# A change to a kernel

A Trainium2 kernel in raw Bass. Each change is traced through the code before it is run; then its result is given, and at the end why.

## The kernel

This version passes the check below. Parts that the changes do not touch are left out, as marked.

~~~python
import math
from contextlib import ExitStack
import concourse.bass as bass
from concourse import mybir
FP32 = mybir.dt.float32
FP16 = mybir.dt.float16
I32 = mybir.dt.int32
ALU = mybir.AluOpType
ACT = mybir.ActivationFunctionType
AX = mybir.AxisListType
ds = bass.ds
P = 128
# ... lines 13 to 16 left out
BANK = 512
# ... lines 18 to 24 left out
WINDOW = 64
MASKED = -1e30
SLOTS = 128
# ... lines 28 to 41 left out
    def tensor(self, pe):
        pass
# ... lines 44 to 49 left out
class Constants(Beside):
    def __init__(self, nc, S, held, x, rel_emb, bucket_onehot):
        self.S, self.x, self.rel_emb, self.bucket_onehot = S, x, rel_emb, bucket_onehot
        sem = nc.alloc_semaphore
# ... lines 54 to 69 left out
    def gpsimd(self, pool):
# ... lines 71 to 73 left out
        pool.affine_select(out=ident[:, :], in_=ident[:, :], compare_op=ALU.not_equal, fill=1.0,
                           base=0, pattern=[[-1, P]], channel_multiplier=1).then_inc(self.ident_ready, 1)
    def tensor(self, pe):
        pe.wait_ge(self.got_emb, 32)
        for c in range(4):
            pe.matmul(self.bias_ps[:, c, :], self.emb[:, :], self.onehot[:, c * BANK:(c + 1) * BANK],
                      start=True, stop=True).then_inc(self.vec_ready, 1)
        pe.wait_ge(self.ident_ready, 1)
# ... lines 82 to 89 left out
def normalize(nc, S, name, out_T=None, gamma=None, beta=None, src=None, dst=None, beside=None):
    src = S.X if src is None else src
    dst = S.XN if dst is None else dst
    stats_done, aggregated, eps_added, rooted, inverted, normed, turned, copied = S.norm_sems
    calls, turned_calls = S.norm_calls
    S.norm_calls = (calls + 1, turned_calls + (out_T is not None))
    PER = 4
    groups = TILES // PER
    with ExitStack() as held:
# ... lines 99 to 113 left out
        def _(dve):
            def statistics(g):
# ... lines 116 to 123 left out
                dve.tensor_scalar(var[:, tiles], mv[:, tiles, 1], LN_EPS, None, ALU.add).then_inc(eps_added, 1)
            def scale(g):
                tiles = slice(PER * g, PER * g + PER)
                dve.wait_ge(rooted, groups * calls + g + 1)
                dve.reciprocal(rstd[:, tiles], std[:, tiles]).then_inc(inverted, 1)
                dve.wait_ge(inverted, groups * calls + g + 1)
                for i in range(PER * g, PER * g + PER):
                    dve.tensor_scalar(dst[:, i, :], src[:, i, :], mv[:, i, 0:1], rstd[:, i:i + 1],
                                      ALU.subtract, ALU.mult).then_inc(normed, 1)
# ... lines 133 to 139 left out
        def _(act):
# ... lines 141 to 145 left out
            if out_T is not None:
                for g in range(groups):
                    act.wait_ge(turned, TILES * turned_calls + PER * (g + 1))
                    cols = out_T[g]
                    if gamma is None:
                        act.activation(cols, ps[:, g, :], ACT.Copy).then_inc(copied, 1)
# ... lines 152 to 161 left out
def bias_attention(nc, S, Wq, Wkv, Wo, bo, gate_w):
    KB = SEQ // P
    TILE_STEPS = TPB
    UNITS = L0_PAIRS * BATCH
    STEPS = UNITS * TILE_STEPS
    LOOK, RING = 2, 3
    PER_GROUP, GROUP_RING, FLAT_RING = 2, 3, 2
# ... lines 169 to 172 left out
    PROJ, V_PARTS, OUT_PARTS = 4, 2, 2
    COPIES = PROJ + V_PARTS
    sem = nc.alloc_semaphore
# ... lines 176 to 184 left out
    with ExitStack() as held:
# ... lines 186 to 193 left out
        inv = held.enter_context(nc.sbuf_tensor("row_inv", [P, RING, 2], FP32))
# ... lines 195 to 202 left out
        out_ps = held.enter_context(nc.psum_tensor("out_ps", [P, BANK], FP32))
        proj = held.enter_context(nc.psum_tensor("proj", [P, BANK], FP32))
# ... lines 205 to 213 left out
        def _(sp):
            def load(pair):
# ... lines 216 to 219 left out
                for h in range(2):
                    sp.dma_start(table[:, parity, h, :],
                                 toeplitz_rows(S.bias_vec, 2 * pair + h)).then_inc(tables_in[parity], 16)
            def move(G):
# ... lines 224 to 226 left out
                for src in range(QUADS):
                    for dst in range(QUADS):
                        sp.dma_start(probsT1[dst * BLOCK:(dst + 1) * BLOCK, G % GROUP_RING, :, src, :],
                                     flat[src * BLOCK:(src + 1) * BLOCK, G % FLAT_RING, :, dst, :]).then_inc(moved[G % 2], 16)
# ... lines 231 to 236 left out
            for G in range(GROUPS):
                move(G)
                pair, part = divmod(G, BATCH * TILE_STEPS // PER_GROUP)
                if part == 0 and 0 < pair < L0_PAIRS - 1:
                    sp.wait_ge(biased, 2 * TILE_STEPS * BATCH * pair)
                    load(pair + 1)
        @block.tensor
        def _(pe):
            def qk(m):
                u, t = divmod(m, TILE_STEPS)
                b = u % BATCH
                if t == 0:
                    pe.wait_ge(proj_copied, COPIES * u + PROJ)
# ... lines 250 to 264 left out
            def project(u, n):
                which, half = divmod(n, 2)
                b, parity = u % BATCH, (u // BATCH) % 2
                if n == 0:
                    pe.wait_ge(weights_in[parity], 48 * (u // 4 + 1))
                if u > 0:
                    bank_free(u, n)
                if which == 1:
                    tokens = S.XT[:, b * SEQ + half * BANK:b * SEQ + (half + 1) * BANK]
                else:
                    tokens = backwards(S.XT, b * SEQ + SEQ - 1 - half * BANK, BANK)
                pe.matmul(product(u, n), W[:, parity, which, :], tokens, start=True, stop=True).then_inc(projected, 1)
            def project_v(u, part):
                b, parity = u % BATCH, (u // BATCH) % 2
                if u > 0:
                    bank_free(u, PROJ + part)
                dst = product(u, PROJ + part)
                for n in range(KB // V_PARTS):
                    lo = b * SEQ + (KB // V_PARTS * part + n) * P
                    last = pe.matmul(dst[:, n * P:(n + 1) * P], S.XT[:, lo:lo + P], W[:, parity, 2, :],
                                     start=True, stop=True)
                last.then_inc(projected, 1)
# ... lines 287 to 350 left out
        def _(dve):
            def bias_max(m, h):
# ... lines 353 to 360 left out
                dve.tensor_tensor_reduce(probs[:, m % RING, h, :], scores[:, h, :], table[:, parity, h, t * P:t * P + SEQ],
                                         -1.0, 3e38, ALU.add, ALU.min, neg_max[:, m % RING, h:h + 1]).then_inc(biased, 1)
            def invert_sum(m, h):
                dve.wait_ge(exp_done, 2 * m + h + 1)
                dve.reciprocal(inv[:, m % RING, h:h + 1], sums[:, m % RING, h:h + 1]).then_inc(sums_inverted, 1)
# ... lines 366 to 372 left out
            def store_half(n):
# ... lines 374 to 376 left out
                dve.tensor_copy(OT[:, b, hi - BANK:hi], backwards(out_ps, BANK - 1, BANK)).then_inc(half_stored, 1)
            def add_out(u, part):
# ... lines 379 to 383 left out
                dve.tensor_tensor(rows, rows, proj[:, :], ALU.add).then_inc(out_added, 1)
# ... lines 385 to 409 left out
        def _(pool):
            pool.wait_ge(bo_in, 16)
            pool.tensor_tensor(S.X[:, :, :], S.X[:, :, :], bo_rows[:, None, :].broadcast_to([P, TILES, DIM]),
                               ALU.add).then_inc(bo_added, 1)
            for m in range(STEPS):
                for h in range(2):
                    pool.wait_ge(sums_inverted, 2 * m + h + 1)
                    pool.tensor_tensor(probs[:, m % RING, h, :], probs[:, m % RING, h, :],
                                       inv[:, m % RING, h:h + 1].broadcast_to([P, SEQ]), ALU.mult).then_inc(probs_scaled, 1)
        @block.scalar
        def _(act):
            def exponent(m, h):
                act.wait_ge(biased, 2 * m + h + 1)
                if m >= RING:
                    act.wait_ge(sums_inverted, 2 * (m - RING) + h + 1)
                act.activation(probs[:, m % RING, h, :], probs[:, m % RING, h, :], ACT.Exp, bias=neg_max[:, m % RING, h:h + 1],
                               scale=-1.0, accum_out=sums[:, m % RING, h:h + 1]).then_inc(exp_done, 1)
            def copy_turned(m):
# ... lines 428 to 431 left out
                act.activation(probsT0[:, G % GROUP_RING, :, s * P:(s + 1) * P],
                               turned[:, :].rearrange("p (a b) -> p a b", b=P), ACT.Copy).then_inc(turned_copied, 1)
            def copy_projection(u, n):
                b = u % BATCH
                act.wait_ge(projected, COPIES * u + n + 1)
                if n < PROJ:
                    which, half = divmod(n, 2)
                    cols = (qT, kT)[which][:, b, half * BANK:(half + 1) * BANK]
                    act.activation(cols, product(u, n), ACT.Copy,
                                   scale=DH ** -0.5 if which == 0 else 1.0).then_inc(proj_copied, 1)
                else:
                    lo = KB // V_PARTS * (n - PROJ)
                    if n == PROJ and u >= BATCH:
                        act.wait_ge(pv_done, (u - 1) * TILE_STEPS // PER_GROUP)
                    act.activation(v[:, b, lo:lo + KB // V_PARTS, :].rearrange("p a b -> p (a b)"),
                                   product(u, n), ACT.Copy).then_inc(proj_copied, 1)
# ... lines 448 to 460 left out
def experts(nc, S, w1, w2, w3):
# ... lines 462 to 464 left out
    sem = nc.alloc_semaphore
    logits_ready = sem("logits_ready")
    chain, shifted, exped, weights_ready = sem("router_chain"), sem("router_shifted"), sem("router_exp"), sem("router_done")
# ... lines 468 to 470 left out
    with ExitStack() as held:
        logits = held.enter_context(nc.sbuf_tensor("logits", [P, TILES, EXPERTS], FP32))
        top = held.enter_context(nc.sbuf_tensor("route_max", [P, TILES], FP32))
        shift = held.enter_context(nc.sbuf_tensor("route_shift", [P, TILES, EXPERTS], FP32))
        expd = held.enter_context(nc.sbuf_tensor("route_exp", [P, TILES, EXPERTS], FP32))
        total = held.enter_context(nc.sbuf_tensor("route_sum", [P, TILES], FP32))
        inv = held.enter_context(nc.sbuf_tensor("route_inv", [P, TILES], FP32))
# ... lines 478 to 541 left out
        def _(act):
            act.wait_ge(shifted, 1)
# ... lines 544 to 557 left out
        def _(dve):
            links = [0]
            def link(ins):
                links[0] += 1
                ins.then_inc(chain, 1)
                dve.wait_ge(chain, links[0])
# ... lines 564 to 566 left out
            dve.tensor_tensor(shift[:, :, :], logits[:, :, :], top[:, :, None].broadcast_to([P, TILES, EXPERTS]),
                              ALU.subtract).then_inc(shifted, 1)
            dve.wait_ge(exped, 1)
            link(dve.tensor_reduce(total[:, :], expd[:, :, :], AX.X, ALU.add))
            link(dve.reciprocal(inv[:, :], total[:, :]))
            link(dve.tensor_tensor(prob[:, :, :], expd[:, :, :], inv[:, :, None].broadcast_to([P, TILES, EXPERTS]), ALU.mult))
# ... lines 573 to 580 left out
            link(dve.tensor_reduce(rank[:, :, :], beaten[:, :, :, :], AX.X, ALU.add))
            link(dve.scalar_tensor_tensor(weight[:, :, :], rank[:, :, :], 2.0, prob[:, :, :], ALU.is_lt, ALU.mult))
            def gate(k, j, half):
# ... lines 584 to 586 left out
                dve.tensor_tensor(hidden[:, j % 2, half, :], silu[:, half, :], hidden_ps[:, half, 1, :],
                                  ALU.mult).then_inc(gated, 1)
            def add(k, j, e):
# ... lines 590 to 592 left out
                for t in range(4):
                    i = 4 * (j % CHUNKS) + t
                    ins = dve.scalar_tensor_tensor(S.X[:, i, :], y_ps[:, j % 2, t * P:(t + 1) * P],
                                                   weight[:, i, ds(e, 1)], S.X[:, i, :], ALU.mult, ALU.add)
                ins.then_inc(added, 1)
            def steps(k0, e0, last_loop):
                for j in range(PER_LOOP):
# ... lines 600 to 602 left out
                    add(k0 + j, j, e0 + j // CHUNKS)
# ... lines 604 to 608 left out
def window_attention(nc, S):
    R = S.route
    EARLY = 4
    HP, TP = 2, 4
    PAD = WINDOW
    KW, PADDED = P + 2 * PAD, SEQ + 2 * PAD
# ... lines 615 to 617 left out
    LOOK, AHEAD, RING = 3, 2, 4
    PROJ = 4
    V_PARTS = [range(0, 2), range(2, 4), range(4, 6), range(6, VB)]
    NV = len(V_PARTS)
    sem = nc.alloc_semaphore
    projected, proj_copied = sem("l_projected"), sem("l_proj_copied")
    v_ready, v_copied, padded = sem("l_v_ready"), sem("l_v_copied"), sem("l_padded")
# ... lines 625 to 629 left out
    DESCENT = {s: EARLY + s for s in range(len(R.temps) - 1 - EARLY)}
    FIRST_CHOICE = len(DESCENT) + 1
    CHOICE = {FIRST_CHOICE + n: n for n in range(R.ROUNDS) if FIRST_CHOICE + n < STEPS}
    with ExitStack() as held:
# ... lines 634 to 642 left out
        inv = held.enter_context(nc.sbuf_tensor("l_inv", [P, RING, HP, 2], FP32))
# ... lines 644 to 646 left out
        out_ps = held.enter_context(nc.psum_tensor("l_out_ps", [P, BANK], FP32))
        sum_ps = held.enter_context(nc.psum_tensor("cd_sum_ps", [P, BANK], FP32))
        proj = held.enter_context(nc.psum_tensor("l_proj", [P, BANK], FP32))
        v_ps = held.enter_context(nc.psum_tensor("l_v_ps", [P, BANK], FP32))
        block = held.enter_context(nc.Block())
        PARTS = [(n // 2, n % 2) for n in range(PROJ)]
        FIRST_PROJ = [scores[:, 0, :], scores[:, 1, :], turned[:, 0, :], turned[:, 1, :]]
        W = S.light_qkv
# ... lines 655 to 662 stand in the diff
            sp.dma_start(S.score_dram.rearrange("r (j c) -> (r j) c", c=R.SUB), R.e[:, :]).then_inc(R.hops, 16)
            sp.wait_ge(R.hops, R.SCORE_OUT)
            sp.dma_start(R.score4[:, :], S.score_dram).then_inc(R.hops, 16)
            sp.dma_start(R.left[:, 0, :], S.score_dram).then_inc(R.hops, 16)
        @block.gpsimd
        def _(pool):
            pool.memset(masks[:, :, :], 0.0).then_inc(masks_zeroed, 1)
            for b in range(2):
# ... lines 671 to 673 left out
            pool.affine_select(out=masks[:, :, :], in_=masks[:, :, :], compare_op=ALU.is_ge, fill=MASKED, base=0,
                               pattern=[[0, 3], [1, KW]], channel_multiplier=-1).then_inc(mask_link, 1)
            pool.wait_ge(mask_link, 1)
            pool.affine_select(out=masks[:, :, :], in_=masks[:, :, :], compare_op=ALU.is_ge, fill=MASKED,
                               base=2 * WINDOW, pattern=[[0, 3], [-1, KW]], channel_multiplier=1).then_inc(mask_link, 1)
# ... lines 679 to 681 left out
            for s in range(STEPS):
# ... lines 683 to 685 left out
                pool.tensor_tensor(probs_n[:, s % RING, :, :, :].rearrange("p h t k -> p (h t) k"),
                                   probs[:, s % RING, :, :, :].rearrange("p h t k -> p (h t) k"),
                                   inv[:, s % RING, :, :].rearrange("p h t -> p (h t)")[:, :, None].broadcast_to([P, HP * 2, KW]),
                                   ALU.mult).then_inc(scaled, 1)
        @block.tensor
        def _(pe):
            def qk(s):
                u, tp = s // TP, s % TP
                b = u % BATCH
                if tp == 0:
                    pe.wait_ge(proj_copied, PROJ * (u + 1))
# ... lines 697 to 702 left out
                                         qT[h * DH:(h + 1) * DH, b, qt * P:(qt + 1) * P],
                                         kT[h * DH:(h + 1) * DH, b, qt * P:qt * P + KW], start=True, stop=True)
                last.then_inc(scores_ready, 1)
            def project(u, n):
                which, half = PARTS[n]
                pair, b = u // BATCH, u % BATCH
                if n == 0 and u == 0:
                    pe.wait_ge(R.qkv_in, 48)
# ... lines 711 to 725 stand in the diff
                pe.wait_ge(scaled, s + 1)
                if s >= 1:
                    pe.wait_ge(turned_copied, s)
                for h in range(HP):
                    for t in range(2):
                        for kb in range(2):
                            n = 2 * t + kb
                            last = pe.transpose(turned[:, h, n * P:(n + 1) * P],
                                                probs_n[:, s % RING, h, t, kb * P:(kb + 1) * P], S.ident[:, :])
                last.then_inc(turned_ready, 1)
            def pv(s):
# ... lines 737 to 739 left out
                if tp == 0:
                    pe.wait_ge(v_copied, NV * (u + 1))
                if s >= 1:
                    pe.wait_ge(stored, s)
                for t in range(2):
                    qt = 2 * tp + t
                    for kb in range(2):
                        for h in range(HP):
                            last = pe.matmul(out_ps[h * DH:(h + 1) * DH, t * P:(t + 1) * P],
                                             v[:, b, qt + kb, h * DH:(h + 1) * DH], probsT[:, s % 2, h, t, kb, :],
                                             start=kb == 0, stop=kb == 1)
                last.then_inc(pv_done, 1)
            def sum_exponentials(n):
                pe.wait_ge(R.expd, n + 1)
                pe.matmul(sum_ps[:, 0:1], R.same_row[:, :], R.part[:, :], start=True, stop=True).then_inc(R.summed, 1)
# ... lines 755 to 782 stand in the diff
        @block.vector
        def _(dve):
            def mask_max(s):
                tp = s % TP
                dve.wait_ge(scores_ready, s + 1)
                if s >= RING:
                    dve.wait_ge(exp_done, s - RING + 1)
                dve.nop(nofuse=True)
                for h in range(HP):
                    for t in range(2):
                        qt = 2 * tp + t
                        m = 1 if qt == 0 else 2 if qt == TPB - 1 else 0
                        ins = dve.tensor_tensor_reduce(neg[:, s % RING, h, t, :], scores[:, h, t * KW:(t + 1) * KW],
                                                       masks[:, m, :], -1.0, 3e38, ALU.add, ALU.min,
                                                       neg_max[:, s % RING, h, t:t + 1])
                ins.then_inc(masked, 1)
            def invert(s):
# ... lines 800 to 802 left out
                dve.reciprocal(inv[:, s % RING, :, :], sums[:, s % RING, :, :]).then_inc(inverted, 1)
            def store(s):
                u, tp = s // TP, s % TP
                pair, b = u // BATCH, u % BATCH
                dve.wait_ge(pv_done, s + 1)
                cols = b * SEQ + tp * 2 * P
                dve.tensor_copy(S.OTL[:, pair, cols:cols + 2 * P], out_ps[:, 0:2 * P]).then_inc(stored, 1)
            links = [0]
            def link(ins):
                links[0] += 1
                ins.then_inc(R.chain, 1)
                dve.wait_ge(R.chain, links[0])
# ... lines 815 to 836 stand in the diff
                dve.nop(nofuse=True)
                dve.match_replace(R.left[:, (n + 1) % 2, :], R.best8[:, :], R.left[:, n % 2, :], -1.0).then_inc(R.chosen8, 1)
                dve.wait_ge(R.chosen8, 2 * n + 2)
                dve.nop(nofuse=True)
            start_descent()
            for n in range(EARLY):
                descend(n)
            dve.wait_ge(masks_ready, 2)
            for s in range(LOOK):
                mask_max(s)
            for s in range(AHEAD):
                invert(s)
            for s in range(STEPS):
                if s in DESCENT:
                    descend(DESCENT[s])
                if s + LOOK < STEPS:
                    mask_max(s + LOOK)
# ... lines 854 to 857 left out
                if s + AHEAD < STEPS:
                    invert(s + AHEAD)
# ... lines 860 to 863 left out
        def _(act):
            def exponent(s):
                act.wait_ge(masked, s + 1)
                if s >= RING:
                    act.wait_ge(scaled, s - RING + 1)
                    act.wait_ge(inverted, s - RING + 1)
                for h in range(HP):
                    for t in range(2):
                        ins = act.activation(probs[:, s % RING, h, t, :], neg[:, s % RING, h, t, :], ACT.Exp,
                                             bias=neg_max[:, s % RING, h, t:t + 1], scale=-1.0,
                                             accum_out=sums[:, s % RING, h, t:t + 1])
                ins.then_inc(exp_done, 1)
            def copy_turned(s):
# ... lines 877 to 879 left out
                act.activation(probsT[:, s % 2, :, :, :, :].rearrange("p h t a b -> p (h t a b)"),
                               turned[:, :, :].rearrange("p h n -> p (h n)"), ACT.Copy).then_inc(turned_copied, 1)
            def copy_projection(u, n):
                which, half = PARTS[n]
                b = u % BATCH
                act.wait_ge(projected, PROJ * u + n + 1)
                lo = half * BANK
                if which == 0:
                    ins = act.activation(qT[:, b, lo:lo + BANK], product(u, n), ACT.Copy, scale=DH ** -0.5)
                else:
                    ins = act.activation(kT[:, b, PAD + lo:PAD + lo + BANK], product(u, n), ACT.Copy)
                ins.then_inc(proj_copied, 1)
            def copy_v(u, part):
                act.wait_ge(v_ready, NV * u + part + 1)
                kbs = V_PARTS[part]
                act.activation(v[:, u % BATCH, kbs[0]:kbs[-1] + 1, :].rearrange("p a b -> p (a b)"),
                               v_ps[:, 0:len(kbs) * P], ACT.Copy).then_inc(v_copied, 1)
            def exponentials(n):
                act.wait_ge(R.shifted, n + 1)
                if n + 1 < len(R.temps):
# ... lines 900 to 924 stand in the diff
                    copy_projection((PROJ + s + LOOK) // PROJ, (s + LOOK) % PROJ)
                if u + 1 < UNITS:
                    copy_v(u + 1, tp)
class Combine(Beside):
    def __init__(self, nc, S, held):
        self.S = S
        self.out_ready, self.added = nc.alloc_semaphore("c_out_ready"), nc.alloc_semaphore("c_added")
        self.ps = held.enter_context(nc.psum_tensor("c_ps", [P, 4, BANK], FP32))
    def tensor(self, pe):
        for i in range(TILES):
            b, t = i // TPB, i % TPB
            pe.matmul(self.ps[:, i // 4, (i % 4) * P:(i % 4 + 1) * P], self.S.slotT[:, b, t * P:(t + 1) * P],
                      self.S.heavy[:, b, :], start=True, stop=True).then_inc(self.out_ready, 1)
    def before_group(self, dve, g):
        dve.wait_ge(self.out_ready, 4 * g + 4)
        rows = self.S.X[:, 4 * g:4 * g + 4, :].rearrange("p a b -> p (a b)")
        dve.tensor_tensor(rows, rows, self.ps[:, g, :], ALU.add).then_inc(self.added, 1)
        dve.wait_ge(self.added, g + 1)
class Route:
    ROWS, SUB = 4, 32
    ROUNDS = SLOTS // 8
    LOGK = math.log(SLOTS * 9.0 / 8.0)
    S_OUT, S_IN, SCORE_OUT, SCORE_IN, RANK_OUT, RANK_IN = 16, 48, 64, 96, 112, 144
    def __init__(self, nc, held):
        cur, self.temps = 4.0, []
        for _ in range(20):
            self.temps.append(max(cur, 0.03))
            cur = max(cur * 0.7, 0.03)
        self.temps.append(cur)
        sem = nc.alloc_semaphore
# ... lines 955 to 991 stand in the diff
        sem = nc.alloc_semaphore
        self.tok_in, self.s_ready, self.s_copied = sem("tok_in"), sem("s_ready"), sem("s_copied")
        self.blocks_ready, self.blocks_copied = sem("blocks_ready"), sem("blocks_copied")
        self.own_link, self.gb_in = sem("own_link"), sem("ln_gb_in")
        self.toks = held.enter_context(nc.sbuf_tensor("toks", [P, 2], FP32))
        self.s_rows = held.enter_context(nc.sbuf_tensor("s_rows", [2, TOKENS], FP32))
        self.s_ps = held.enter_context(nc.psum_tensor("s_ps", [2, 3, BANK], FP32))
        self.blocks_ps = held.enter_context(nc.psum_tensor("blocks_ps", [P, BANK], FP32))
    def sync(self, sp):
        R, S, a = self.S.route, self.S, self.a
# ... lines 1002 to 1013 left out
        sp.dma_start(R.s[:, :], S.s_dram.rearrange("r (j c) -> (r j) c", c=R.SUB)).then_inc(R.hops, 16)
        sp.dma_start(R.s4[:, :], S.s_dram.rearrange("r (b n) -> (r b) n", b=BATCH)).then_inc(R.hops, 16)
    def gpsimd(self, pool):
        R = self.S.route
        for b in range(BATCH):
            for side in (0, SEQ + WINDOW):
                pool.memset(self.S.XLT[:, b, side:side + WINDOW], 0.0).then_inc(R.edges_zeroed, 1)
        pool.memset(R.own4[:, :], 1.0).then_inc(self.own_link, 1)
        pool.wait_ge(self.own_link, 1)
        pool.affine_select(out=R.own4[:, :], in_=R.own4[:, :], compare_op=ALU.is_ge, fill=0.0, base=0,
                           pattern=[[1, P]], channel_multiplier=-R.SUB).then_inc(self.own_link, 1)
        pool.wait_ge(self.own_link, 2)
        pool.affine_select(out=R.own4[:, :], in_=R.own4[:, :], compare_op=ALU.is_ge, fill=0.0, base=R.SUB - 1,
                           pattern=[[-1, P]], channel_multiplier=R.SUB).then_inc(R.own_ready, 1)
    def tensor(self, pe):
        R, S = self.S.route, self.S
        pe.wait_ge(self.tok_in, 32)
        for c in range(4):
            if c == 3:
                pe.wait_ge(self.s_copied, 1)
            pe.matmul(self.s_ps[:, c % 3, :], self.toks[:, :], S.XT[:, c * BANK:(c + 1) * BANK],
                      start=True, stop=True).then_inc(self.s_ready, 1)
        pe.wait_ge(R.own_ready, 1)
        pe.matmul(self.blocks_ps[:, 0:P], R.own4[:, :], R.own4[:, :], start=True, stop=True).then_inc(self.blocks_ready, 1)
    def vector(self, dve):
        R = self.S.route
# ... lines 1040 to 1046 left out
def route_slots(nc, S, a):
    R = S.route
    ROWS = R.ROWS
    sem = nc.alloc_semaphore
    hops, chain, iota_ready, ranked = R.hops, sem("slots_chain"), sem("iota_ready"), sem("ranked")
# ... lines 1052 to 1054 left out
    with ExitStack() as held:
# ... lines 1056 to 1067 left out
        light_ps = held.enter_context(nc.psum_tensor("light_ps", [P, TILES // 4, BANK], FP32))
# ... lines 1069 to 1083 left out
        def _(pool):
            pool.memset(ones4[:, :], 1.0).then_inc(iota_ready, 1)
            pool.iota(number[:, :], pattern=[[1, SLOTS]], base=1, channel_multiplier=0,
                      allow_small_or_imprecise_dtypes=True).then_inc(iota_ready, 1)
            pool.iota(slot_of_p[:, :], pattern=[[1, 1]], base=1, channel_multiplier=1,
                      allow_small_or_imprecise_dtypes=True).then_inc(iota_ready, 1)
            pool.wait_ge(null_in, 16)
            pool.affine_select(out=null_rows[:, :, :], in_=null_row[:, None, :].broadcast_to([ROWS, BATCH, DIM]),
                               compare_op=ALU.is_equal, fill=0.0, base=0, pattern=[[-1, BATCH], [0, DIM]],
                               channel_multiplier=1).then_inc(null_ready, 1)
        @block.tensor
        def _(pe):
            def project_light(g):
                for i in range(4 * g, 4 * g + 4):
                    b, t = i // TPB, i % TPB
                    dst = light_ps[:, g, (i % 4) * P:(i % 4 + 1) * P]
                    for pair in range(L1_PAIRS):
                        pe.matmul(dst, S.OTL[:, pair, i * P:(i + 1) * P], R.light_wo[:, pair, :], start=pair == 0,
# ... lines 1102 to 1117 left out
        def _(dve):
            links = [0]
            def link(ins):
                links[0] += 1
                ins.then_inc(chain, 1)
                dve.wait_ge(chain, links[0])
# ... lines 1124 to 1128 left out
            dve.tensor_tensor(slot4[:, :], place[:, :], chosen[:, :], ALU.mult).then_inc(ranked, 1)
            dve.tensor_tensor(gain[:, 1, :], R.score4[:, :], gain[:, 0, :], ALU.add).then_inc(ranked, 1)
# ... lines 1131 to 1138 left out
            def add_light(g):
                dve.wait_ge(light_ready, g + 1)
                rows = S.X[:, 4 * g:4 * g + 4, :].rearrange("p a b -> p (a b)")
                dve.tensor_tensor(rows, rows, light_ps[:, g, :], ALU.add).then_inc(light_added, 1)
# ... lines 1143 to 1149 left out
def routed_attention(nc, S, a):
    ROWS, KEYS = 4, SLOTS + 1
# ... lines 1152 to 1154 left out
    sem = nc.alloc_semaphore
    w_in, picked, picked_copied = sem("h_in"), sem("h_picked"), sem("h_picked_copied")
    kvw_turned, kvw_copied, chain, nv_ready = sem("kvw_turned"), sem("kvw_copied"), sem("h_chain"), sem("null_v_ready")
# ... lines 1158 to 1163 left out
    with ExitStack() as held:
# ... lines 1165 to 1186 left out
        top = held.enter_context(nc.sbuf_tensor("h_top", [P, L1_HEADS], FP32))
# ... lines 1188 to 1190 left out
        inv = held.enter_context(nc.sbuf_tensor("h_inv", [P, L1_HEADS], FP32))
# ... lines 1192 to 1310 left out
        def _(act):
            act.wait_ge(kvw_turned, 1)
            for half in range(2):
                act.activation(kvwT[:, 4 * half:4 * half + 4, :].rearrange("p a b -> p (a b)"), ps[:, 4 + half, :],
                               ACT.Copy).then_inc(kvw_copied, 1)
# ... lines 1316 to 1320 left out
            for b in range(BATCH):
                act.wait_ge(qk_turned, b + 1)
                act.activation(qT[:, b, :, :].rearrange("p a b -> p (a b)"), ps[:, 3, :], ACT.Copy).then_inc(qk_copied, 1)
                act.activation(kT[:, b, :, 0:SLOTS], ps[:, 4, :].rearrange("p (a b) -> p a b", b=P),
                               ACT.Copy).then_inc(qk_copied, 1)
# ... lines 1326 to 1330 left out
            def copy_probs(b):
# ... lines 1332 to 1334 left out
                for n in range(2):
                    act.activation(pT[:, 4 * n:4 * n + 4, :].rearrange("p a b -> p (a b)"), ps[:, 5 + n, :],
                                   ACT.Copy).then_inc(p_copied, 1)
                act.activation(p_nullT[:, :], ps[0:L1_HEADS, 7, 0:P], ACT.Copy).then_inc(p_copied, 1)
            def copy_output(b):
# ... lines 1340 to 1342 left out
                act.activation(o[:, :], ps[:, OUT_BANK[b], :], ACT.Copy).then_inc(o_copied, 1)
            def copy_turned_output(b):
# ... lines 1345 to 1347 left out
                act.activation(oT[:, :, :].rearrange("p a b -> p (a b)"), ps[:, OUT_T_BANK[b], :], ACT.Copy).then_inc(o_turned_copied, 1)
# ... lines 1349 to 1357 left out
        def _(dve):
            links = [0]
            def link(ins):
                links[0] += 1
                ins.then_inc(chain, 1)
                dve.wait_ge(chain, links[0])
# ... lines 1364 to 1369 left out
            dve.tensor_reduce(ssq[:, :], sq[:, :, :], AX.X, ALU.add).then_inc(squared, 1)
# ... lines 1371 to 1373 left out
            for row in range(ROWS):
                dve.tensor_scalar(xs[:, row, :], got[:, row, 0:DIM], rnorm[:, row:row + 1], DIM ** 0.5,
                                  ALU.mult, ALU.mult).then_inc(normed, 1)
# ... lines 1377 to 1408 left out
            for b in range(BATCH):
# ... lines 1410 to 1424 left out
                dve.tensor_tensor(pr[:, :, :], ex[:, :, :], inv[:, :, None].broadcast_to([P, L1_HEADS, KEYS]),
                                  ALU.mult).then_inc(p_ready, 1)
            for b in range(BATCH):
                dve.wait_ge(y_ready, b + 1)
                dve.tensor_scalar(S.heavy[:, b, :], ps[:, Y_BANK[b], 0:DIM], got[:, b, DIM + 2 * ROPE:DIM + 2 * ROPE + 1], None,
                                  ALU.mult).then_inc(y_done, 1)
def fp4_scale_and_round(dve, link, first_wait, work, src):
    top, inv, y, expo, scale, magic, rounded = work
    shape = [src.shape[0], src.shape[1], 16]
    link(dve.tensor_reduce(top, src, AX.X, ALU.max, apply_absolute_value=True))
# ... lines 1435 to 1442 left out
class Fp4Weights:
# ... lines 1444 to 1449 left out
        sem = nc.alloc_semaphore
        self.loaded, self.chain, self.rounded, self.unshifted, self.done = (
            sem("fw_in"), sem("fw_chain"), sem("fw_rounded"), sem("fw_unshifted"), sem("fw_done"))
# ... lines 1453 to 1462 left out
    def jobs(self):
        for j, (raw, out) in enumerate(((self.gate_up_raw[:, :, :, :].rearrange("p a b c -> p (a b c)"),
# ... lines 1465 to 1467 left out
            y, expo, magic, value = [w[0:rows, n, 0:cols].rearrange("p (b n) -> p b n", n=16)
# ... lines 1469 to 1475 left out
    def vector(self, dve):
        links = [0]
        def link(ins):
            links[0] += 1
            ins.then_inc(self.chain, 1)
            dve.wait_ge(self.chain, links[0])
        dve.wait_ge(self.loaded, 48)
        for raw, out, rows, cols, work in self.jobs():
            fp4_scale_and_round(dve, link, lambda: None, work, raw.rearrange("p (b n) -> p b n", n=16)).then_inc(self.rounded, 1)
    def gpsimd(self, pool):
        for j, (raw, out, rows, cols, work) in enumerate(self.jobs()):
            scales, shift, value = work[4:]
            pool.wait_ge(self.rounded, j + 1)
            pool.tensor_tensor(value, value, shift, ALU.subtract).then_inc(self.unshifted, 1)
            pool.wait_ge(self.unshifted, j + 1)
            pool.tensor_tensor(out.rearrange("p (b n) -> p b n", n=16), value,
                               scales[:, :, None].broadcast_to([rows, cols // 16, 16]), ALU.mult).then_inc(self.done, 1)
def fp4_ffn(nc, S, out):
# ... lines 1494 to 1504 left out
    sem = nc.alloc_semaphore
    chain, rounded_ready, unshifted, rounded_done = sem("f_chain"), sem("f_rounded"), sem("f_unshifted"), sem("f_job_done")
# ... lines 1507 to 1509 left out
    with ExitStack() as held:
# ... lines 1511 to 1515 left out
        magic = held.enter_context(nc.sbuf_tensor("f_magic", [P, 2, COLS], FP32))
# ... lines 1517 to 1530 left out
        def work(rows, cols, ring):
# ... lines 1532 to 1657 left out
        def _(pool):
            def finish(j, rows, cols, ring, dst):
                top, inv, y, expo, scales, shift, value = work(rows, cols, ring)
# ... lines 1661 to 1677 left out
        def _(dve):
            def begin(j, rows, cols, ring, src):
                step = [0]
                def link(ins):
                    step[0] += 1
                    ins.then_inc(chain, 1)
                    dve.wait_ge(chain, LINKS * j + step[0])
# ... lines 1685 to 1694 left out
            def add(g, ring):
# ... lines 1696 to 1719 left out
        S.fp4_weights = Fp4Weights(nc, kept, a["L1_ffn_w_gate"], a["L1_ffn_w_up"], a["L1_ffn_w_down"])
# ... lines 1721 to 1728 left out
        S.XN = S.src[:, :, 0:DIM]
        normalize(nc, S, "ln2", chunks(S.XT))
        S.route = Route(nc, held)
        with (nc.sbuf_tensor("XLT", [P, BATCH, SEQ + 2 * WINDOW], FP32) as S.XLT,
              nc.sbuf_tensor("light_qkv", [P, 3 * L1_HEADS * DH], FP32) as S.light_qkv):
# ... lines 1734 to 1742 left out
        S.XN = S.XT[:, :].rearrange("p (i d) -> p i d", d=DIM)
        normalize(nc, S, "ln3", beside=lambda stack: Combine(nc, S, stack))
def program(nc, a, out):
    S = Shared()
    S.X = nc.alloc_sbuf_tensor("X", [P, TILES, DIM], FP32)
    S.XT = nc.alloc_sbuf_tensor("XT", [P, TOKENS], FP32)
    S.ident = nc.alloc_sbuf_tensor("ident", [P, P], FP32)
    S.gateT = nc.alloc_sbuf_tensor("gateT", [P, EXPERTS], FP32)
    S.wo_in, S.gate_in = nc.alloc_semaphore("wo_in"), nc.alloc_semaphore("gate_in")
    S.s_dram = nc.dram_tensor("s_dram", [2, TOKENS], FP32, kind="Internal").ap()
    S.score_dram = nc.dram_tensor("score_dram", [4, SEQ], FP32, kind="Internal").ap()
    S.rank_dram = nc.dram_tensor("rank_dram", [4, SEQ], FP32, kind="Internal").ap()
    S.bias_vec = nc.dram_tensor("bias_vec", [L0_HEADS, 2 * SEQ], FP32, kind="Internal").ap()
    S.norm_sems = [nc.alloc_semaphore(f"norm_{n}") for n in
                   ("stats", "aggregated", "eps_added", "rooted", "inverted", "normed", "turned", "copied")]
    S.norm_calls = (0, 0)
# ... lines 1759 to 1782 left out
~~~

## The check

Each version is built for the chip and then run in the instruction-level simulator with its race detector on. The run must end, and the outputs must be finite and agree with the reference within bounds. A version can fail by a data race, a semaphore race, a deadlock, NaN or inf, wrong values, a read of memory that it has not written, or a refusal by the build. The simulator fills memory that was never written with NaN and refuses most reads of bytes that still belong to an earlier tile.

## Change 1, to the kernel above

~~~diff
--- before.py
+++ after.py
@@ -655,8 +655,11 @@
         def weights(which, pair):
             lo = which * L1_HEADS * DH + pair * P
             return W[:, lo:lo + P]
+        FIRST_V = [v_ps, proj, out_ps, v_ps]
         def product(u, n):
             return FIRST_PROJ[n] if u == 0 else proj[:, :]
+        def v_product(u, part):
+            return FIRST_V[part] if u == 0 else v_ps
         @block.sync
         def _(sp):
             sp.wait_ge(R.scored, 1)
@@ -711,15 +714,19 @@
                     pe.wait_ge(R.edges_zeroed, 2 * BATCH)
                 if u > 0:
                     pe.wait_ge(proj_copied, PROJ * u + n)
+                if u == 1 and n == 0:
+                    pe.wait_ge(v_copied, 2)
                 lo = PAD + half * BANK
                 pe.matmul(product(u, n), weights(which, pair), S.XLT[:, b, lo:lo + BANK],
                           start=True, stop=True).then_inc(projected, 1)
             def project_v(u, part):
                 pair, b = u // BATCH, u % BATCH
-                if NV * u + part > 0:
+                if u > 0:
                     pe.wait_ge(v_copied, NV * u + part)
+                elif part == NV - 1:
+                    pe.wait_ge(v_copied, 1)
                 for n, kb in enumerate(V_PARTS[part]):
-                    last = pe.matmul(v_ps[:, n * P:(n + 1) * P], S.XLT[:, b, kb * P:(kb + 1) * P], weights(2, pair),
+                    last = pe.matmul(v_product(u, part)[:, n * P:(n + 1) * P], S.XLT[:, b, kb * P:(kb + 1) * P], weights(2, pair),
                                      start=True, stop=True)
                 last.then_inc(v_ready, 1)
             def turn_probs(s):
@@ -755,28 +762,33 @@
             pe.wait_ge(padded, 4)
             pe.wait_ge(R.max_reduced, 1)
             pe.matmul(sum_ps[:, 0:1], R.own4[:, :], R.smax4[:, :], start=True, stop=True).then_inc(R.max_spread, 1)
-            pe.wait_ge(R.chain, 2)
-            for n in range(PROJ):
+            pe.wait_ge(R.chain, 1)
+            project(0, 0)
+            sum_exponentials(0)
+            for n in range(1, 3):
                 project(0, n)
-                if n % 2 == 1:
-                    sum_exponentials(n // 2)
-            for part in range(NV):
+            sum_exponentials(1)
+            project(0, 3)
+            for part in range(2):
                 project_v(0, part)
-                if part % 2 == 1:
-                    sum_exponentials(2 + part // 2)
-            for n in range(LOOK):
-                project(1, n)
+            sum_exponentials(2)
+            for part in range(2, NV):
+                project_v(0, part)
+            project(1, 0)
+            sum_exponentials(3)
             for s in range(LOOK):
                 qk(s)
+                if s + 1 < LOOK:
+                    project(1, s + 1)
             for s in range(STEPS):
                 u, tp = s // TP, s % TP
+                if s in DESCENT:
+                    sum_exponentials(DESCENT[s])
                 turn_probs(s)
                 if PROJ + s + LOOK < PROJ * UNITS:
                     project((PROJ + s + LOOK) // PROJ, (s + LOOK) % PROJ)
                 if u + 1 < UNITS:
                     project_v(u + 1, tp)
-                if s in DESCENT:
-                    sum_exponentials(DESCENT[s])
                 if s + LOOK < STEPS:
                     qk(s + LOOK)
                 pv(s)
@@ -815,22 +827,23 @@
             def start_descent():
                 dve.wait_ge(R.hops, R.S_IN)
                 dve.tensor_reduce(R.smax4[:, :], R.s4[:, :], AX.X, ALU.max).then_inc(R.max_reduced, 1)
-                link(dve.memset(R.m[:, :], 0.0))
+                dve.memset(R.c[:, :], -R.temps[0] * R.LOGK)
                 dve.memset(R.w[:, :], 0.0).then_inc(R.shifted, 1)
                 dve.wait_ge(R.max_spread, 1)
                 link(dve.tensor_copy(R.smax[:, :], sum_ps[:, 0:1]))
             def descend(n):
-                temp = R.temps[n]
-                dve.tensor_scalar(R.c[:, :], R.m[:, :], -1.0, temp * R.LOGK, ALU.mult, ALU.add)
-                dve.wait_ge(R.summed, n + 1)
-                add_scaled_log(dve, link, R.log, R.a[:, :], sum_ps[:, 0:1], -temp, R.c[:, :])
+                dve.wait_ge(R.logged, n + 1)
+                if n > 0:
+                    dve.wait_ge(R.chain, links[0])
+                link(dve.scalar_tensor_tensor(R.neg_a[:, :], R.log[:, :], R.temps[n], R.c[:, :], ALU.mult, ALU.add))
                 if n + 2 < len(R.temps):
-                    dve.tensor_scalar(R.relu[:, :], R.s[:, :], R.a[:, :], 0.0, ALU.add, ALU.max)
-                    link(dve.scalar_tensor_tensor(R.m[:, :], R.a[:, :], -1.0, R.smax[:, :], ALU.mult, ALU.min))
-                    dve.scalar_tensor_tensor(R.w[:, :], R.s[:, :], R.m[:, :], R.relu[:, :], ALU.subtract,
-                                             ALU.subtract).then_inc(R.shifted, 1)
+                    link(dve.tensor_scalar(R.m[:, :], R.neg_a[:, :], R.smax[:, :], None, ALU.min))
+                    dve.tensor_scalar(R.w[:, :], R.s[:, :], R.neg_a[:, :], R.m[:, :], ALU.min,
+                                      ALU.subtract).then_inc(R.shifted, 1)
+                    dve.tensor_scalar(R.c[:, :], R.m[:, :], -R.temps[n + 1] * R.LOGK, None, ALU.add).then_inc(R.chain, 1)
+                    links[0] += 1
                 else:
-                    dve.tensor_scalar(R.w[:, :], R.s[:, :], R.a[:, :], 0.0, ALU.add, ALU.min).then_inc(R.shifted, 1)
+                    dve.tensor_scalar(R.w[:, :], R.s[:, :], R.neg_a[:, :], 0.0, ALU.subtract, ALU.min).then_inc(R.shifted, 1)
             def choose8(n):
                 dve.max(R.best8[:, :], R.left[:, n % 2, :]).then_inc(R.chosen8, 1)
                 dve.wait_ge(R.chosen8, 2 * n + 1)
@@ -900,25 +913,35 @@
                     act.activation(R.e[:, :], R.w[:, :], ACT.Exp, scale=1.0 / R.temps[n], accum_out=R.part[:, :]).then_inc(R.expd, 1)
                 else:
                     act.activation(R.e[:, :], R.w[:, :], ACT.Exp, scale=1.0 / R.temps[n]).then_inc(R.scored, 1)
+            def logarithm(n):
+                act.wait_ge(R.summed, n + 1)
+                act.activation(R.log[:, :], sum_ps[:, 0:1], ACT.Ln).then_inc(R.logged, 1)
+            exponentials(0)
             for n in range(PROJ):
+                copy_projection(0, n)
                 if n % 2 == 0:
-                    exponentials(n // 2)
-                copy_projection(0, n)
-            for part in range(NV):
-                if part % 2 == 0:
-                    exponentials(2 + part // 2)
+                    logarithm(n // 2)
+                else:
+                    exponentials(n // 2 + 1)
+            for part in range(2):
                 copy_v(0, part)
-            for n in range(LOOK):
+            logarithm(2)
+            copy_v(0, 2)
+            exponentials(3)
+            copy_v(0, 3)
+            copy_projection(1, 0)
+            logarithm(3)
+            for n in range(1, LOOK):
                 copy_projection(1, n)
-            for s in range(AHEAD):
-                exponent(s)
+                exponent(n - 1)
+            exponentials(EARLY)
             for s in range(STEPS):
                 u, tp = s // TP, s % TP
                 if s in DESCENT:
-                    exponentials(DESCENT[s])
-                elif s == len(DESCENT):
-                    exponentials(len(R.temps) - 1)
+                    logarithm(DESCENT[s])
                 copy_turned(s)
+                if s in DESCENT:
+                    exponentials(DESCENT[s] + 1)
                 if s + AHEAD < STEPS:
                     exponent(s + AHEAD)
                 if PROJ + s + LOOK < PROJ * UNITS:
@@ -955,37 +978,21 @@
         self.hops, self.chain = sem("route_hops"), sem("route_chain")
         self.own_ready, self.max_reduced, self.max_spread = sem("own4_ready"), sem("row_max"), sem("row_max_spread")
         self.shifted, self.expd, self.summed, self.scored = sem("cd_shifted"), sem("cd_exp"), sem("cd_summed"), sem("cd_scored")
+        self.logged = sem("cd_logged")
         self.chosen8 = sem("route_chosen8")
         def tensor(name, *shape):
             return held.enter_context(nc.sbuf_tensor(name, list(shape), FP32))
         self.s4, self.s = tensor("s4", self.ROWS, SEQ), tensor("s128", P, self.SUB)
         self.own4, self.same_row = tensor("own4", self.ROWS, P), tensor("same_row", P, P)
         self.smax4, self.smax = tensor("smax4", self.ROWS, 1), tensor("smax", P, 1)
-        self.a, self.m, self.c = tensor("cd_a", P, 1), tensor("cd_m", P, 1), tensor("cd_c", P, 1)
-        self.relu, self.w, self.e = tensor("cd_relu", P, self.SUB), tensor("cd_w", P, self.SUB), tensor("cd_e", P, self.SUB)
-        self.part, self.log = tensor("cd_part", P, 1), tensor("cd_log", P, 8)
+        self.neg_a, self.m, self.c = tensor("cd_neg_a", P, 1), tensor("cd_m", P, 1), tensor("cd_c", P, 1)
+        self.w, self.e = tensor("cd_w", P, self.SUB), tensor("cd_e", P, self.SUB)
+        self.part, self.log = tensor("cd_part", P, 1), tensor("cd_log", P, 1)
         self.score4, self.left = tensor("score4", self.ROWS, SEQ), tensor("left4", self.ROWS, 2, SEQ)
         self.best8 = tensor("best8", self.ROWS, 8)
         self.light_wo, self.wo_in = tensor("light_wo", P, L1_PAIRS, DIM), sem("light_wo_in")
         self.qkv_in = sem("light_qkv_in")
         self.edges_zeroed = sem("light_edges_zeroed")
-def add_scaled_log(dve, link, work, dst, value, factor, base):
-    k, m, above, below, v, v2, series = [work[:, n:n + 1] for n in range(7)]
-    bits = value.bitcast(I32)
-    link(dve.tensor_scalar(m.bitcast(I32), bits, 0x007FFFFF, 0x3F800000, ALU.bitwise_and, ALU.bitwise_or))
-    dve.tensor_scalar(above, m, math.sqrt(2.0), None, ALU.add)
-    link(dve.tensor_scalar(below, m, math.sqrt(2.0), 2.0 * factor, ALU.subtract, ALU.mult))
-    link(dve.reciprocal(m, above))
-    dve.tensor_scalar(k.bitcast(I32), bits, 23, None, ALU.logical_shift_right)
-    link(dve.tensor_tensor(v, below, m, ALU.mult))
-    dve.tensor_scalar(k, k.bitcast(I32), -126.5, factor * math.log(2.0), ALU.add, ALU.mult)
-    link(dve.tensor_tensor(v2, v, v, ALU.mult))
-    unit = (2.0 * factor) ** 2
-    dve.tensor_tensor(k, k, base, ALU.add)
-    link(dve.tensor_scalar(series, v2, 1.0 / (9.0 * unit ** 4), 1.0 / (7.0 * unit ** 3), ALU.mult, ALU.add))
-    for n in (5, 3, 1):
-        link(dve.tensor_scalar(series, series, v2, 1.0 / (n * unit ** ((n - 1) // 2)), ALU.mult, ALU.add))
-    link(dve.scalar_tensor_tensor(dst, series, v, k, ALU.mult, ALU.add))
 class RouteScores(Beside):
     def __init__(self, nc, S, a, gb, held):
         self.S, self.a, self.gb = S, a, gb
~~~

### Trace

1. The diff, hunk by hunk.
- 655: adds `FIRST_V = [v_ps, proj, out_ps, v_ps]` and `v_product(u, part)`; three PSUM banks.
- 711: `project` gains `v_copied >= 2` at u=1, n=0. `project_v` waits only when u > 0, or `v_copied >= 1` at u=0, part 3. Its matmul now writes `v_product(u, part)`.
- 755: PE prologue order; chain wait 2 becomes 1; `sum_exponentials(DESCENT[s])` moves to the head of the step.
- 815: DVE descent rewritten over `R.neg_a`, `R.m`, `R.c`, `R.w`, waiting on `R.logged`.
- 900: ACT gains `logarithm(n)` and a new prologue order.
- 955: new semaphore `cd_logged`, `log` shrinks to [P,1], `cd_a` and `cd_relu` go, `add_scaled_log` is removed.

2. Arithmetic of the descent. Old: a = -m + t·LOGK - t·log(sum), m' = min(-a, smax), w = s - m' - max(s+a, 0). New: `neg_a = log * temp + c` with c = m - t·LOGK, so neg_a = -a. `min(s, neg_a) - m` equals s - max(s - neg_a, 0) - m. First trip: m = 0 gives c = -temps[0]·LOGK, as memset. There are 21 temps; n runs 0 to 19. At n=18 c takes `temps[19]`; at n=19 the else branch computes min(s - neg_a, 0). The values agree.

3. Chain semaphore and DVE reuse. `start_descent` links only the `smax` copy, so chain reaches 1 and PE's `wait_ge(R.chain, 1)` protects `sum_ps` column 0 from the first sum. In `descend(0)`: neg_a makes 2, m makes 3, c makes 4 with `links[0]` raised by hand. `descend(1)` waits for 4 before it reads c and overwrites neg_a. At n=19 the same wait covers the c of n=18. The memset of `R.c` has no increment, but a later DVE instruction's chain increment is waited before c is read, on a queue the Trainium skill calls strict FIFO. Closed.

4. Can `sum_ps`, `R.log`, `R.w` or `R.part` be overwritten early? `logarithm(n)` waits `summed >= n+1`; `descend(n)` waits `logged >= n+1`; `exponentials(n+1)` waits `shifted >= n+2`; `sum_exponentials(n+1)` waits `expd >= n+2`. One ring, each buffer consumed before its next writer. The Ln operand is PSUM read by ScalarE into SBUF, which is legal. `log` [P,1] is written before DVE reads it.

5. Deadlock in the prologue? ACT: exp 0, copy(0,0), log 0, copy(0,1), exp 1, copy(0,2), log 1, copy(0,3), exp 2, copy_v 0 and 1, log 2, copy_v 2, exp 3, copy_v 3, copy(1,0), log 3. PE: project 0, sum 0, project 1 and 2, sum 1, project 3, v parts 0 and 1, sum 2, v parts 2 and 3, project(1,0), sum 3. Each sum needs only the preceding exp, each log only the preceding sum. Part 3 waits `v_copied >= 1`, issued before log 2 on ACT. `project(1,0)` waits proj_copied 4 and v_copied 2, both reachable. In the loop, step 0 has sum 4 behind exp 4 and ahead of log 4; step 15 ends with log 19 and exp 20, which raises `scored`. No cycle appears in the printed waits.

6. PSUM writers of the first V projection. Part 0 writes `v_ps[:, 0:256]`, part 1 `proj[:, 0:256]`, part 2 `out_ps[:, 0:256]`, part 3 `v_ps` again. With SEQ + 2·64 = 1152 columns there are 9 blocks, so part 3 covers blocks 6 to 8 and writes `v_ps[:, 0:384]`. `proj` is not used by unit 0 keys and queries, which use `FIRST_PROJ`; `out_ps` is first used by `pv(0)` after `v_copied >= 4`. On the writing side the banks are free.

7. Who reads those banks? Question: does `copy_v` follow `v_product`? The kernel prints
`act.activation(v[:, u % BATCH, kbs[0]:kbs[-1] + 1, :]..., v_ps[:, 0:len(kbs) * P], ACT.Copy).then_inc(v_copied, 1)`.
These are lines 892 to 896; the ACT hunk starts at old line 900. The hunk headers also leave no gap: the 815 hunk turns 22 lines into 23, taking the offset from 12 to 13, and the next header reads -900, +913. So `copy_v` is unchanged. It reads `v_ps` for all four parts.

8. Follow unit 0. `copy_v(0, 1)` waits `v_ready >= 2`, then reads `v_ps[:, 0:256]`, which holds part 0, not part 1. `copy_v(0, 2)` waits `v_ready >= 3` and reads `v_ps[:, 0:256]` too. Meanwhile PE's part 3 waits only `v_copied >= 1`, met by `copy_v(0, 0)`, then writes `v_ps[:, 0:384]`.

9. Does anything else order the ACT read in `copy_v(0, 1)` against that PE write? PE's waits before it: `expd >= 3` for sum 2, raised by exp 2, which ACT issues before any `copy_v`; and `v_copied >= 1`. Neither reaches `copy_v(0, 1)`, as `v_copied >= 2` would. ACT's wait `v_ready >= 2` comes from part 1, before part 3. So read and write of the same bytes are unordered. In time they also meet: once `copy_v(0, 0)` raises v_copied, PE starts three matmuls while ACT starts the next copy. The Trainium skill's PSUM page states that TensorE writing and ScalarE accessing one bank and quadrant together is a collision. `copy_v(0, 2)` is unordered with the same write as well.

10. Had no race been flagged, v blocks 2 to 5 of unit 0 would hold part 0's or part 3's data, giving finite wrong attention output. Nothing reads the first `proj` and `out_ps` V results, so `project(1, 0)` and its wait add no further fault.

11. Forecast. The descent rewrite, chain counts and schedule close. The fault is the split between `v_product` on PE and the fixed `v_ps` in `copy_v`: an unordered PE write and ACT read of `v_ps` on every schedule, met in the prologue before the wrong V values reach an output. A data race should be reported first, with wrong values behind it.

Verdict before the run: it fails with a data race (chance of passing: 3 in 100).

### Result

The version failed with a data race.

~~~text
PsumBankConflict: PSUM bank conflict (core 0): PE WRITE(l_v_ps) and the earlier Activation READ(l_v_ps) both use PSUM bank 7, partitions 0-31, and nothing orders them: the earlier instruction is Activation instruction #588 and engine PE is only synchronized with Activation instructions through #587.
Prior Instruction I-12545 : ACT Activation wait:S[l_v_ready]>=2 out=[dt.float32@l_v_set+256:[[2304, 128], [1, 256]]] in=[dt.float32@l_v_ps_set:[[512, 128], [1, 256]], 0, 1, 0] func=ActivationFunctionType.Copy  update:S[l_v_copied]++1
Current Instruction I-10885 :  PE Matmult wait:S[l_v_copied]>=1 out=[dt.float32@l_v_ps_set:[[512, 128], [1, 128]]] in=[dt.float32@light_qkv_set+1024:[[1536, 128], [1, 128]], dt.float32@XLT_set+768:[[2304, 128], [1, 128]]] start_tensor_calc=True stop_tensor_calc=True tile_size=(128, 128) tile_position=(0, 0) 
~~~

## Trying a fix

Steps 7 to 9 found this fault: the message's Activation #588, waiting `l_v_ready` >= 2, is `copy_v(0, 1)` reading `l_v_ps`; the PE write waiting `l_v_copied` >= 1 is part 3. The copy must read the bank that `v_product` names, which leaves the new overlap in place.

~~~diff
--- before.py
+++ after.py
@@ -907,5 +907,5 @@
                 kbs = V_PARTS[part]
                 act.activation(v[:, u % BATCH, kbs[0]:kbs[-1] + 1, :].rearrange("p a b -> p (a b)"),
-                               v_ps[:, 0:len(kbs) * P], ACT.Copy).then_inc(v_copied, 1)
+                               v_product(u, part)[:, 0:len(kbs) * P], ACT.Copy).then_inc(v_copied, 1)
             def exponentials(n):
                 act.wait_ge(R.shifted, n + 1)
~~~

With the copy following `v_product`, part 3 rewrites `v_ps` only after its sole earlier reader, `copy_v(0, 0)`. The `proj` read precedes `project(1, 0)` through `v_copied` >= 2, and the `out_ps` read precedes `pv(0)` through `v_copied` >= 4. No count or allocation changes. The remaining risk is a fault hidden in the rewritten descent or in its order against left-out waits; steps 3 to 5 hold on a recount, so a pass is likely. Chance of passing: 90 in 100.

The patched version passed the check.

The run confirms that, with `copy_v` reading `v_product(u, part)`, no race is reported and the outputs agree with the reference within bounds; the patched version was not run on a chip. The patch cures the fault and gives up nothing of the change. Restoring the waits and `v_ps` for all four parts should also mend it (not run), at the cost of the three-bank split. No run tested the descent hunks alone.

## Why change 1 failed

The deciding rule comes from the simulator's bank check: TensorE and ScalarE accesses to one PSUM bank and the same partitions must be ordered. Before the change, `if NV * u + part > 0:` made part 3 wait for `v_copied` 3, so every earlier copy out of `v_ps` had finished.

A chip would be harmed (not run): the PSUM page of the Trainium skill says such an overlap raises `PSUM_COLLISION` and mostly returns wrong reads; even without overlap, part 1's copy takes part 0's or part 3's product.

The trace in hindsight. The forecast was right, by the real cause. Steps 7 to 9 decided it: the copy reads the wrong bank, and nothing orders it against part 3's write. Step 9 goes too far in saying that the two accesses also meet in time. `copy_v(0, 1)` may start once part 1 is done, while PE still has sum 2 and part 2 to issue before part 3, and the message shows only that the order is missing. Step 6 used a value of SEQ and VB that is not printed; the row pitch of 2304 and the offset 768 in the message bear it out. The second fault, the wrong V blocks 2 to 5 in step 10, was not shown by a run; the patched version does not have it. The failing run settles nothing about the descent rewrite; the patched version's run found no fault in it.

To carry over. When a change spreads a producer over several PSUM banks and loosens its waits to match, check that the consumer reads the bank that the producer wrote, and that every earlier reader of a bank being rewritten is still ordered before the write, by the loosened wait or by another.
